# A change to a kernel

A Trainium2 kernel in Tile. Each change is traced through the code before it is run; then its result is given, and at the end why.

## The inputs

From the reference program:

~~~python
kernel_name = 'mk_conv_seq_d2_conv_nhwc256_87b617'
~~~

The reference program's inputs, by name, type and shape:

~~~text
x: float32 [4, 64, 64, 256]
L0_conv_norm_g: float32 [256]
L0_conv_norm_b: float32 [256]
L0_conv_in_proj_W: float32 [256, 768]
L0_conv_fwd_xproj_W: float32 [384, 64]
L0_conv_fwd_dt_W: float32 [48, 384]
L0_conv_fwd_dt_b: float32 [384]
L0_conv_fwd_A_log: float32 [384, 8]
L0_conv_fwd_D: float32 [384]
L0_conv_bwd_xproj_W: float32 [384, 64]
L0_conv_bwd_dt_W: float32 [48, 384]
L0_conv_bwd_dt_b: float32 [384]
L0_conv_bwd_A_log: float32 [384, 8]
L0_conv_bwd_D: float32 [384]
L0_conv_dw_kernel: float32 [3, 3, 1, 384]
L0_conv_pw_W: float32 [384, 384]
L0_conv_gate: float32 [384]
L0_conv_out_W: float32 [384, 256]
L0_conv_norm2_g: float32 [256]
L0_conv_norm2_b: float32 [256]
L0_conv_fuse_W1: float32 [256, 512]
L0_conv_fuse_b1: float32 [512]
L0_conv_fuse_W2: float32 [512, 256]
L0_conv_fuse_b2: float32 [256]
L1_conv_Wf: float32 [256, 32]
L1_conv_bf: float32 [32]
L1_conv_Wg: float32 [256, 32]
L1_conv_bg: float32 [32]
L1_conv_Wh: float32 [256, 256]
L1_conv_bh: float32 [256]
L1_conv_Wo: float32 [256, 256]
L1_conv_bo: float32 [256]
L1_conv_gamma: float32 [1]
~~~

## The kernel

This version passes the check below.

~~~python
from contextlib import ExitStack
import concourse.bass as bass
import concourse.tile as tile
from concourse import mybir
from concourse.masks import make_identity
from concourse._compat import with_exitstack
F32 = mybir.dt.float32
AF = mybir.ActivationFunctionType
ALU = mybir.AluOpType
AX = mybir.AxisListType
PSUM = bass.MemoryType.PSUM
DRAM = bass.MemoryType.DRAM
P = 128
DIM = 256
INNER = 384
NST = 8
RANK = 48
KD = DIM // P
KI = INNER // P
KF = 2 * DIM // P
VBUF = 6
ROWS = 8
TOK = 512
CK = DIM // 8
EPS = 1e-5
SHARE = 0.78
RATE = 5.65
_VECS = [
    ("norm_g", KD), ("norm_b", KD), ("norm2_g", KD), ("norm2_b", KD), ("fuse_b1", KF),
    ("dt_b_f", KI), ("dt_b_b", KI), ("D_f", KI), ("D_b", KI), ("gate", KI),
    ("A_f", KI * NST), ("A_b", KI * NST), ("dw", KI * 9), ("bh", KD), ("bf", 1), ("bg", 1), ("gamma", 1),
]
_AT, _n = {}, 0
for _k, _w in _VECS:
    _AT[_k] = (_n, _n + _w)
    _n += _w
NVEC = _n
@with_exitstack
def block_then_attention_kernel(
    ctx: ExitStack,
    tc: tile.TileContext,
    x: bass.AP,
    vecs: bass.AP,
    rows: bass.AP,
    w_in: bass.AP,
    w_x: bass.AP,
    w_dt: bass.AP,
    w_pw: bass.AP,
    w_out: bass.AP,
    w1: bass.AP,
    w2: bass.AP,
    w_f: bass.AP,
    w_g: bass.AP,
    w_h: bass.AP,
    w_o: bass.AP,
    out: bass.AP,
):
    nc = tc.nc
    B, H, W, _ = x.shape
    NBLK = H // ROWS
    N = H * W
    const = ctx.enter_context(tc.tile_pool(name="const", bufs=1))
    dram = ctx.enter_context(tc.tile_pool(name="dram", bufs=1, space=DRAM))
    x1d = [dram.tile([P, 4 * DIM], F32, name=f"x1d{i}") for i in range(B * NBLK)]
    gTd = [dram.tile([P // 2, TOK], F32, name=f"gTd{i}") for i in range(B * NBLK)]
    vod = [dram.tile([P, 4 * (DIM + 1)], F32, name=f"vod{i}") for i in range(B * NBLK)]
    ident = const.tile([P, P], F32, name="ident")
    make_identity(nc, ident)
    vec = const.tile([P, NVEC], F32, name="vec")
    nc.sync.dma_start(out=vec, in_=vecs)
    row = const.tile([P, 2, DIM], F32, name="row")
    nc.scalar.dma_start(out=row, in_=rows)
    def v(name, i=0, n=1):
        a = _AT[name][0] + i
        return vec[:, a : a + n]
    xv = x.rearrange("b (i wr t2) (wc t1) c -> b i t2 wr wc (t1 c)", t2=2, wr=ROWS // 2, t1=2)
    ov = out.rearrange("b (i wr t2) (wc t1) c -> b i t2 wr wc (t1 c)", t2=2, wr=ROWS // 2, t1=2)
    wp = ctx.enter_context(tc.tile_pool(name="w", bufs=1))
    win = wp.tile([P, KD, 2 * INNER], F32, name="win")
    nc.sync.dma_start(out=win, in_=w_in.rearrange("(k p) f -> p k f", p=P))
    wx = wp.tile([P, KI, P], F32, name="wx")
    nc.scalar.dma_start(out=wx, in_=w_x.rearrange("(k p) f -> p k f", p=P))
    wdt = wp.tile([P, INNER], F32, name="wdt")
    nc.scalar.dma_start(out=wdt, in_=w_dt)
    wpw = wp.tile([P, KI, INNER], F32, name="wpw")
    nc.sync.dma_start(out=wpw, in_=w_pw.rearrange("(k p) f -> p k f", p=P))
    wout = wp.tile([P, KI, DIM], F32, name="wout")
    nc.scalar.dma_start(out=wout, in_=w_out.rearrange("(k p) f -> p k f", p=P))
    wf1 = wp.tile([P, KD, 2 * DIM], F32, name="wf1")
    nc.sync.dma_start(out=wf1, in_=w1.rearrange("(k p) f -> p k f", p=P))
    wf2 = wp.tile([P, KF, DIM], F32, name="wf2")
    nc.scalar.dma_start(out=wf2, in_=w2.rearrange("(k p) f -> p k f", p=P))
    wfg = []
    for j in range(2):
        t = wp.tile([P, KD, P], F32, name=f"w_fg{j}")
        for h, src in ((j, w_f), (1 - j, w_g)):
            nc.scalar.dma_start(
                out=t[:, :, 64 * h : 64 * h + 64],
                in_=src.rearrange("(k p) f -> p k f", p=P)[:, :, 64 * h : 64 * h + 64],
            )
        wfg.append(t)
    one = ctx.enter_context(tc.tile_pool(name="one", bufs=1))
    two = ctx.enter_context(tc.tile_pool(name="two", bufs=2))
    three = ctx.enter_context(tc.tile_pool(name="three", bufs=3))
    st = ctx.enter_context(tc.tile_pool(name="st", bufs=4))
    vp = ctx.enter_context(tc.tile_pool(name="vp", bufs=VBUF))
    ps = ctx.enter_context(tc.tile_pool(name="ps", bufs=4, space=PSUM))
    pss = ctx.enter_context(tc.tile_pool(name="pss", bufs=1, space=PSUM))
    pso = ctx.enter_context(tc.tile_pool(name="pso", bufs=2, space=PSUM))
    NKC = N // P
    QB = 256
    NQ = N // QB
    NI = NKC // 4
    def bank():
        return ps.tile([P, TOK], F32, tag="ps", name="bank")
    b_in = wp.tile([P, 2 * KI], F32, name="b_in")
    b_f1 = wp.tile([P, KF], F32, name="b_f1")
    for wt, vb, vg, bt, nf in (
        (win, "norm_b", "norm_g", b_in, 2 * KI),
        (wf1, "norm2_b", "norm2_g", b_f1, KF),
    ):
        pb = bank()
        for f in range(nf):
            for k in range(KD):
                nc.tensor.matmul(
                    pb[:, f : f + 1], lhsT=wt[:, k, f * P : (f + 1) * P], rhs=v(vb, k),
                    start=(k == 0), stop=(k == KD - 1),
                )
        if bt is b_in:
            nc.vector.tensor_copy(bt, pb[:, :nf])
        else:
            nc.vector.tensor_tensor(bt, pb[:, :nf], v("fuse_b1", 0, KF), ALU.add)
        for k in range(KD):
            nc.vector.tensor_scalar(wt[:, k, :], wt[:, k, :], v(vg, k), None, ALU.mult)
    a_sc = wp.tile([P, 2, KI * NST], F32, name="a_sc")
    for d, name in enumerate(("A_f", "A_b")):
        nc.scalar.activation(a_sc[:, d, :], v(name, 0, KI * NST), AF.Exp)
    nc.vector.tensor_scalar(a_sc, a_sc, -1.0, None, ALU.mult)
    dsum = wp.tile([P, KI], F32, name="dsum")
    nc.vector.tensor_tensor(dsum, v("D_f", 0, KI), v("D_b", 0, KI), ALU.add)
    alpha = wp.tile([P, KI], F32, name="alpha")
    nc.scalar.activation(alpha, v("gate", 0, KI), AF.Sigmoid)
    half_a = wp.tile([P, KI], F32, name="half_a")
    nc.vector.tensor_scalar(half_a, alpha, 0.5, None, ALU.mult)
    one_a = wp.tile([P, KI], F32, name="one_a")
    nc.vector.tensor_scalar(one_a, alpha, -1.0, 1.0, ALU.mult, ALU.add)
    mhalf = wp.tile([P, 4], F32, name="mhalf")
    nc.gpsimd.memset(mhalf, -0.5)
    wv = wp.tile([P, KD, DIM], F32, name="wv")
    bv = wp.tile([P, DIM], F32, name="bv")
    wh = one.tile([P, KD, DIM], F32, tag="ff", name="wh")
    nc.sync.dma_start(out=wh, in_=w_h.rearrange("(k p) f -> p k f", p=P))
    wo = one.tile([P, KD, DIM], F32, tag="zs", name="wo")
    nc.scalar.dma_start(out=wo, in_=w_o.rearrange("(k p) f -> p k f", p=P))
    whT = one.tile([P, KD, DIM], F32, tag="yz", name="whT")
    for k in range(KD):
        pw = bank()
        for j in range(KD):
            nc.tensor.transpose(pw[:, j * P : (j + 1) * P], wh[:, j, k * P : (k + 1) * P], ident)
        nc.scalar.copy(whT[:, k, :], pw[:, :DIM])
    for j in range(KD):
        pw = bank()
        for k in range(KD):
            nc.tensor.matmul(
                pw[:, :DIM], lhsT=whT[:, k, j * P : (j + 1) * P], rhs=wo[:, k, :],
                start=(k == 0), stop=(k == KD - 1),
            )
        nc.vector.tensor_scalar(wv[:, j, :], pw[:, :DIM], v("gamma"), None, ALU.mult)
    bhw = one.tile([P, KD, P], F32, tag="y", name="bhw")
    for k in range(KD):
        nc.vector.tensor_copy(bhw[:, k, :], v("bh", k).to_broadcast([P, P]))
    pb = bank()
    for k in range(KD):
        nc.tensor.matmul(
            pb[:, :DIM], lhsT=bhw[:, k, :], rhs=wo[:, k, :], start=(k == 0), stop=(k == KD - 1)
        )
    nc.vector.tensor_tensor(bv, pb[:, :DIM], row[:, 1, :], ALU.add)
    nc.vector.tensor_scalar(bv, bv, v("gamma"), None, ALU.mult)
    xp = wp.tile([P, KI, ROWS + 2, W + 2], F32, name="xp")
    nc.gpsimd.memset(xp, 0.0)
    wide = [two.tile([P, 2 * TOK], F32, tag="pt", name="wide") for _ in range(2)]
    small = [vp.tile([P, 2 * (DIM + 1)], F32, tag="vt", name="small") for _ in range(3)]
    diags = [t[:, a : a + P] for t in wide for a in range(0, 2 * TOK, P)]
    diags += [t[:, a : a + P] for t in small for a in range(0, 4 * P, P)]
    for j in range(9 * KI):
        nc.vector.tensor_scalar(diags[j], ident, v("dw", j), None, ALU.mult)
    vst = wp.tile([P, 4, DIM + 1], F32, name="vst")
    nc.gpsimd.memset(vst, 1.0)
    nmws = []
    for i in range(4):
        t = wp.tile([P, P], F32, name=f"nmw{i}")
        nc.gpsimd.memset(t, 0.0)
        nmws.append(t)
    heads, steps, us, merged, gates, keys = {}, {}, {}, {}, {}, {}
    ready = {"head": -1, "halo": -1, "tail": -1, "image": 0}
    def layernorm(dst, src):
        stats = st.tile([P, 4, 6], F32, tag="stats", name="stats")
        mv = st.tile([P, 4, 2], F32, tag="mv", name="mv")
        for t in range(4):
            nc.vector.bn_stats(stats[:, t, :], src[:, t, :])
        for t in range(4):
            nc.vector.bn_aggr(mv[:, t, :], stats[:, t, :])
        ve = st.tile([P, 4], F32, tag="ve", name="ve")
        rstd = st.tile([P, 4], F32, tag="rstd", name="rstd")
        nc.gpsimd.tensor_scalar(ve, mv[:, :, 1], EPS, None, ALU.add)
        nc.gpsimd.tensor_tensor(rstd, ve, mhalf, ALU.pow)
        yield 2.5
        for t in range(4):
            nc.vector.tensor_scalar(
                dst[:, t, :], src[:, t, :], mv[:, t, 0:1], rstd[:, t : t + 1], ALU.subtract, ALU.mult
            )
        yield 2.5
    def to_channels(dst, src):
        for k in range(KD):
            pt = bank()
            for t in range(4):
                nc.tensor.transpose(pt[:, t * P : (t + 1) * P], src[:, t, k * P : (k + 1) * P], ident)
            nc.scalar.copy(dst[:, k, :], pt)
            yield 0.44
    def load_rows(dst, at):
        b, i = divmod(at, NBLK)
        for t2 in range(2):
            for wr in range(ROWS // 2):
                nc.sync.dma_start(
                    out=dst[wr * 32 : (wr + 1) * 32, 2 * t2 : 2 * t2 + 2, :].rearrange("p t c -> p (t c)"),
                    in_=xv[b, i, t2, wr],
                )
    def load_head(at):
        xt = one.tile([P, 4, DIM], F32, tag="norm", name="xt")
        load_rows(xt, at)
        heads[at] = xt
    def head(at):
        xt = heads.pop(at)
        yield from layernorm(xt, xt)
        xnT = two.tile([P, KD, TOK], F32, tag="xnT", name="xnT")
        yield from to_channels(xnT, xt)
        xc = three.tile([P, KI, TOK], F32, tag="xc", name="xc")
        for f in range(KI):
            pp = bank()
            for k in range(KD):
                nc.tensor.matmul(
                    pp, lhsT=win[:, k, f * P : (f + 1) * P], rhs=xnT[:, k, :],
                    start=(k == 0), stop=(k == KD - 1),
                )
            nc.scalar.activation(xc[:, f, :], pp, AF.Identity, bias=b_in[:, f : f + 1])
            yield 1.72
        heads[at] = xnT, xc
        ready["head"] = at
    def gate(at):
        xnT = heads[at][0]
        zs = one.tile([P, KI, TOK], F32, tag="zs", name="zs")
        for f in range(KI):
            pz = bank()
            for k in range(KD):
                nc.tensor.matmul(
                    pz, lhsT=win[:, k, INNER + f * P : INNER + (f + 1) * P], rhs=xnT[:, k, :],
                    start=(k == 0), stop=(k == KD - 1),
                )
            nc.scalar.activation(zs[:, f, :], pz, AF.Silu, bias=b_in[:, KI + f : KI + f + 1])
        gates[at] = zs
        yield 5.2
    def prepare(at):
        _, xc = heads[at]
        pj = bank()
        for k in range(KI):
            nc.tensor.matmul(pj, lhsT=wx[:, k, :], rhs=xc[:, k, :], start=(k == 0), stop=(k == KI - 1))
        proj = one.tile([P, TOK], F32, tag="proj", name="proj")
        nc.scalar.copy(proj, pj)
        yield 2.58
        pbc = ps.tile([P, 4, 2, 64], F32, tag="ps", name="pbc")
        for t in range(4):
            nc.tensor.transpose(pbc[:, t].rearrange("p d e -> p (d e)"), proj[:, t * P : (t + 1) * P], ident)
        bc = two.tile([P, 4, 2, 2 * NST], F32, tag="bc", name="bc")
        nc.vector.tensor_copy(bc, pbc[:, :, :, RANK:])
        cbn = st.tile([P, 8, NST], F32, tag="cbn", name="cbn")
        bc8 = bc.rearrange("p t d e -> p (t d) e")
        nc.vector.tensor_tensor(cbn, bc8[:, :, :NST], bc8[:, :, NST:], ALU.mult)
        cb = st.tile([P, 8], F32, tag="cb", name="cb")
        nc.vector.tensor_reduce(cb, cbn, AX.X, ALU.add)
        yield 1.1
        if at > 0:
            yield from gate(at - 1)
        dts = [two.tile([P, KI, TOK], F32, tag="dt", name="dt") for _ in range(2)]
        for f in range(KI):
            pds = [bank() for _ in range(2)]
            for d in range(2):
                nc.tensor.matmul(
                    pds[d], lhsT=wdt[64 * d : 64 * d + RANK, f * P : (f + 1) * P],
                    rhs=proj[64 * d : 64 * d + RANK, :], start=True, stop=True,
                )
            for d in range(2):
                nc.scalar.activation(
                    dts[d][:, f, :], pds[d], AF.Silu, bias=v("dt_b_b" if d else "dt_b_f", f)
                )
        steps[at] = bc, cb, dts, {}
        decays(at, 0, 0)
        yield 3.3
    def decays(at, n, d):
        _, _, dts, es = steps[at]
        e = three.tile([P, KI, 3 * P], F32, tag="e", name="e")
        lo = P * (1 - d)
        for f in range(KI):
            nc.scalar.activation(
                e[:, f, :], dts[d][:, f, lo : lo + 3 * P], AF.Exp,
                scale=a_sc[:, d, f * NST + n : f * NST + n + 1],
            )
        es[d, n] = e
    def inputs(at, d):
        _, xc = heads[at]
        dts = steps[at][2]
        u = two.tile([P, 4, INNER], F32, tag="u", name="u")
        for f in range(KI):
            uT = two.tile([P, TOK], F32, tag="uT", name="uT")
            nc.vector.tensor_tensor(uT, dts[d][:, f, :], xc[:, f, :], ALU.mult)
            pu = bank()
            for t in range(4):
                nc.tensor.transpose(pu[:, t * P : (t + 1) * P], uT[:, t * P : (t + 1) * P], ident)
            nc.scalar.copy(u[:, :, f * P : (f + 1) * P], pu.rearrange("p (t c) -> p t c", t=4))
            yield 1.04
        us[at, d] = u
    def scan(at, ensue):
        bc, cb, dts, es = steps[at]
        if at == 0:
            yield from inputs(at, 0)
        yield from inputs(at, 1)
        decays(at, 0, 1)
        u = us[at, 0], us[at, 1]
        y = one.tile([P, 4, INNER], F32, tag="y", name="y")
        for t in range(4):
            nc.scalar.activation(y[:, t, :], u[0][:, t, :], AF.Copy, scale=cb[:, 2 * t : 2 * t + 1])
        for t in range(4):
            nc.vector.scalar_tensor_tensor(
                y[:, t, :], u[1][:, t, :], cb[:, 2 * t + 1 : 2 * t + 2], y[:, t, :], ALU.mult, ALU.add
            )
            if t % 2:
                yield 1.1
        order = ((0, 1, 2, 3), (3, 2, 1, 0))
        hs = {}
        def turned(d, j):
            n, k = divmod(j, 3)
            off = (order[d][k + 1] - (1 - d)) * P
            pa = bank()
            for f in range(KI):
                nc.tensor.transpose(pa[:, f * P : (f + 1) * P], es[d, n][:, f, off : off + P], ident)
            return pa
        def decayed(d, j, pa):
            n, k = divmod(j, 3)
            t0 = order[d][k]
            p = three.tile([P, INNER], F32, tag="p", name="p")
            if k == 0:
                nc.vector.scalar_tensor_tensor(
                    p, pa[:, :INNER], bc[:, t0, d, n : n + 1], u[d][:, t0, :], ALU.mult, ALU.mult
                )
            else:
                nc.vector.tensor_tensor(p, pa[:, :INNER], hs[d], ALU.mult)
            return p
        def given(d, j, p):
            n, k = divmod(j, 3)
            t = order[d][k + 1]
            nc.vector.scalar_tensor_tensor(
                y[:, t, :], p, bc[:, t, d, NST + n : NST + n + 1], y[:, t, :], ALU.mult, ALU.add
            )
        def carried(d, j, p):
            n, k = divmod(j, 3)
            if k < 2:
                t = order[d][k + 1]
                hs[d] = three.tile([P, INNER], F32, tag="h", name="h")
                nc.vector.scalar_tensor_tensor(
                    hs[d], u[d][:, t, :], bc[:, t, d, n : n + 1], p, ALU.mult, ALU.add
                )
        pas = turned(0, 0), None
        for j in range(3 * NST + 1):
            n, k = divmod(j, 3)
            first, second = j < 3 * NST, j > 0
            if k == 2 and n + 1 < NST:
                decays(at, n + 1, 1)
            if k == 1 and n + 1 < NST:
                decays(at, n + 1, 0)
            p0 = decayed(0, j, pas[0]) if first else None
            p1 = decayed(1, j - 1, pas[1]) if second else None
            if first:
                given(0, j, p0)
                pas = (turned(0, j + 1) if j + 1 < 3 * NST else None), turned(1, j)
                yield 1.3
                carried(0, j, p0)
            if second:
                carried(1, j - 1, p1)
                given(1, j - 1, p1)
            yield 2.0
            if j == 3 * NST - 2:
                ensue = ensue()
            if j >= 3 * NST - 2:
                for cost in ensue:
                    yield cost
                    if j < 3 * NST and cost > 2.0:
                        break
        merged[at] = y
    def halo(at):
        i = at % NBLK
        xc = heads[at][1]
        if i == 0:
            nc.gpsimd.memset(xp[:, :, 0, :], 0.0)
        else:
            nc.scalar.copy(xp[:, :, 0, :], xp[:, :, ROWS, :])
        for f in range(KI):
            for t2 in range(2):
                nc.scalar.copy(
                    xp[:, f, 1 : ROWS + 1, 1 : W + 1].rearrange(
                        "p (wr t2) (wc t1) -> p t2 t1 wr wc", t2=2, t1=2
                    )[:, t2],
                    xc[:, f, t2 * 256 : (t2 + 1) * 256].rearrange("p (t1 wr wc) -> p t1 wr wc", t1=2, wr=ROWS // 2),
                )
        if i == NBLK - 1:
            nc.gpsimd.memset(xp[:, :, ROWS + 1, :], 0.0)
        else:
            xn = heads[at + 1][1]
            for t1 in range(2):
                nc.scalar.copy(
                    xp[:, :, ROWS + 1, 1 : W + 1].rearrange("p f (wc t1) -> p f t1 wc", t1=2)[:, :, t1],
                    xn[:, :, t1 * P : t1 * P + W // 2],
                )
    def merge(at):
        y = merged.pop(at)
        xc = heads[at][1]
        for f in range(KI):
            py = bank()
            for t in range(4):
                nc.tensor.transpose(py[:, t * P : (t + 1) * P], y[:, t, f * P : (f + 1) * P], ident)
            nc.vector.scalar_tensor_tensor(xc[:, f, :], xc[:, f, :], dsum[:, f : f + 1], py, ALU.mult, ALU.add)
            yield 1.1
    def depthwise(ydw, dense):
        for f in range(KI):
            if dense:
                pc = bank()
                for tap in range(9):
                    dy, dx = divmod(tap, 3)
                    nc.tensor.matmul(
                        pc, lhsT=diags[9 * f + tap], rhs=xp[:, f, dy : dy + ROWS, dx : dx + W],
                        start=(tap == 0), stop=(tap == 8),
                    )
                    if tap in (2, 5):
                        yield 2.6
                nc.scalar.copy(ydw[:, f, :], pc)
                yield 2.6
                continue
            o = ydw[:, f, :].rearrange("p (r c) -> p r c", r=ROWS)
            for tap in range(9):
                dy, dx = divmod(tap, 3)
                x_tap = xp[:, f, dy : dy + ROWS, dx : dx + W]
                w_tap = v("dw", 9 * f + tap)
                if tap == 0:
                    nc.vector.tensor_scalar(o, x_tap, w_tap, None, ALU.mult)
                else:
                    nc.vector.scalar_tensor_tensor(o, x_tap, w_tap, o, ALU.mult, ALU.add)
                if tap % 3 == 2:
                    yield 2.0
    def tail(at):
        b, i = divmod(at, NBLK)
        zs, s = gates.pop(at), heads.pop(at)[1]
        xo = one.tile([P, 4, DIM], F32, tag="xo", name="xo")
        load_rows(xo, at)
        ydw = one.tile([P, KI, TOK], F32, tag="ff", name="ydw")
        yield from depthwise(ydw, b == 0)
        if at + 1 < LAST:
            halo(at + 1)
            yield 0.0
        ready["halo"] = at + 1
        yz = one.tile([P, KI, TOK], F32, tag="yz", name="yz")
        for f in range(KI):
            pw = bank()
            for k in range(KI):
                nc.tensor.matmul(
                    pw, lhsT=wpw[:, k, f * P : (f + 1) * P], rhs=ydw[:, k, :],
                    start=(k == 0), stop=(k == KI - 1),
                )
            for t2 in range(2):
                nc.scalar.activation(
                    yz[:, f, t2 * 256 : (t2 + 1) * 256].rearrange("p (t1 wr wc) -> p t1 wr wc", t1=2, wr=ROWS // 2),
                    pw.rearrange("p (wr t2 wc t1) -> p t2 t1 wr wc", wr=ROWS // 2, t2=2, t1=2)[:, t2],
                    AF.Gelu,
                )
            yield 2.58
        for f in range(KI):
            nc.scalar.activation(yz[:, f, :], yz[:, f, :], AF.Copy, scale=one_a[:, f : f + 1])
        for f in range(KI):
            nc.vector.scalar_tensor_tensor(
                yz[:, f, :], s[:, f, :], half_a[:, f : f + 1], yz[:, f, :], ALU.mult, ALU.add
            )
            nc.vector.tensor_tensor(yz[:, f, :], yz[:, f, :], zs[:, f, :], ALU.mult)
            yield 1.3
        for t2 in range(2):
            po = ps.tile([P, 2, DIM], F32, tag="ps", name="po")
            for t1 in range(2):
                t = 2 * t2 + t1
                for k in range(KI):
                    nc.tensor.matmul(
                        po[:, t1, :], lhsT=yz[:, k, t * P : (t + 1) * P], rhs=wout[:, k, :],
                        start=(k == 0), stop=(k == KI - 1),
                    )
            nc.vector.tensor_tensor(xo[:, 2 * t2 : 2 * t2 + 2, :], po, xo[:, 2 * t2 : 2 * t2 + 2, :], ALU.add)
            yield 3.2
        h2 = one.tile([P, 4, DIM], F32, tag="norm", name="h2")
        yield from layernorm(h2, xo)
        for t in range(4):
            nc.gpsimd.tensor_tensor(xo[:, t, :], xo[:, t, :], row[:, 0, :], ALU.add)
        h2T = one.tile([P, KD, TOK], F32, tag="yz", name="h2T")
        yield from to_channels(h2T, h2)
        if at + 3 < LAST:
            load_head(at + 3)
        ff = one.tile([P, KF, TOK], F32, tag="ff", name="ff")
        for f in range(KF):
            pf = bank()
            for k in range(KD):
                nc.tensor.matmul(
                    pf, lhsT=wf1[:, k, f * P : (f + 1) * P], rhs=h2T[:, k, :],
                    start=(k == 0), stop=(k == KD - 1),
                )
            nc.scalar.activation(ff[:, f, :], pf, AF.Gelu, bias=b_f1[:, f : f + 1])
            yield 1.72
        for t2 in range(2):
            pq = ps.tile([P, 2, DIM], F32, tag="ps", name="pq")
            for t1 in range(2):
                t = 2 * t2 + t1
                for k in range(KF):
                    nc.tensor.matmul(
                        pq[:, t1, :], lhsT=ff[:, k, t * P : (t + 1) * P], rhs=wf2[:, k, :],
                        start=(k == 0), stop=(k == KF - 1),
                    )
            nc.vector.tensor_tensor(xo[:, 2 * t2 : 2 * t2 + 2, :], pq, xo[:, 2 * t2 : 2 * t2 + 2, :], ALU.add)
            yield 4.0
        nc.sync.dma_start(out=x1d[at], in_=xo.rearrange("p t c -> p (t c)"))
        ready["image"] = b
        yield 0.0
        if i == 0:
            keys[b] = two.tile([P, N // 2], F32, tag="fT", name="fT")
        xT = one.tile([P, KD, TOK], F32, tag="ff", name="xT")
        yield from to_channels(xT, xo)
        pf = bank()
        for k in range(KD):
            nc.tensor.matmul(pf, lhsT=wfg[i % 2][:, k, :], rhs=xT[:, k, :], start=(k == 0), stop=(k == KD - 1))
        r, g = 64 * (i % 2), 64 * (1 - i % 2)
        nc.scalar.activation(
            keys[b][r : r + 64, (i // 2) * TOK : (i // 2 + 1) * TOK], pf[r : r + 64, :],
            AF.Identity, bias=v("bf")[r : r + 64, :],
        )
        gst = two.tile([P, TOK], F32, tag="uT", name="gst")
        nc.scalar.activation(gst[g : g + 64, :], pf[g : g + 64, :], AF.Identity, bias=v("bg")[g : g + 64, :])
        nc.sync.dma_start(out=gTd[at], in_=gst[g : g + 64, :])
        yield 1.72
        for t in range(4):
            po = bank()
            for k in range(KD):
                nc.tensor.matmul(
                    po[:, :DIM], lhsT=xT[:, k, t * P : (t + 1) * P], rhs=wv[:, k, :],
                    start=(k == 0), stop=(k == KD - 1),
                )
            nc.vector.tensor_tensor(vst[:, t, :DIM], po[:, :DIM], bv, ALU.add)
            yield 1.2
        nc.sync.dma_start(out=vod[at], in_=vst.rearrange("p t c -> p (t c)"))
    LAST = B * NBLK
    def side(at):
        if at + 1 < LAST:
            yield from head(at + 1)
        if at > 0:
            yield from tail(at - 1)
            ready["tail"] = at - 1
        elif at == 0:
            halo(0)
            ready["halo"] = 0
            load_head(2)
    def first_layer():
        beside = []
        def more():
            while beside:
                cost = next(beside[0], None)
                if cost is not None:
                    return cost
                beside.pop(0)
            return None
        def drain(what, at):
            while ready[what] < at:
                cost = more()
                if cost is None:
                    break
                yield cost
        load_head(0)
        yield from head(0)
        load_head(1)
        yield from prepare(0)
        for at in range(LAST):
            beside.append(side(at))
            def ensue():
                if at + 1 < LAST:
                    yield from drain("head", at + 1)
                    yield from prepare(at + 1)
            credit = 0.0
            for cost in scan(at, ensue):
                yield cost
                credit += SHARE * cost
                while credit > 0.0:
                    cost = more()
                    if cost is None:
                        break
                    credit -= cost
                    yield cost
            yield from drain("halo", at)
            if at + 1 < LAST:
                yield from inputs(at + 1, 0)
            yield from merge(at)
        yield from drain("tail", LAST - 2)
        yield from gate(LAST - 1)
        yield from tail(LAST - 1)
        ready["tail"] = LAST - 1
    layer = first_layer()
    gqs, gas, vts = {}, {}, {}
    def load_queries(b, q):
        gq = three.tile([P, QB], F32, tag="gq", name="gq")
        for h in range(2):
            nc.sync.dma_start(
                out=gq[64 * h : 64 * h + 64, :], in_=gTd[b * NBLK + q // 2][:, (q % 2) * QB : (q % 2 + 1) * QB]
            )
        gqs[b, q] = gq
    def load_values(b, q, i):
        for h in range(2):
            vt = vp.tile([P, 2, DIM + 1], F32, tag="vt", name="vt")
            a = 2 * (i % 2) * (DIM + 1)
            nc.sync.dma_start(
                out=vt.rearrange("p t c -> p (t c)"),
                in_=vod[b * NBLK + 2 * (i // 2) + h][:, a : a + 2 * (DIM + 1)],
            )
            vts[b, q, i, h] = vt
    def largest(b, q):
        fT, gq = keys[b], gqs[b, q]
        for c in range(2):
            mx = st.tile([P, NBLK], F32, tag="mx", name="mx")
            for jj in range(NBLK // 2):
                for h in range(2):
                    r = 64 * h
                    p_s = bank()
                    nc.tensor.matmul(
                        p_s, lhsT=gq[r : r + 64, c * P : (c + 1) * P],
                        rhs=fT[r : r + 64, jj * TOK : (jj + 1) * TOK], start=True, stop=True,
                    )
                    nc.vector.reduce_max(mx[:, 2 * jj + h : 2 * jj + h + 1], p_s, axis=AX.X)
                if jj == NBLK // 2 - 1:
                    for r in (32, 96):
                        nc.vector.tensor_reduce(
                            nmws[2 * (q % 2) + c][:, r : r + 1], mx, AX.X, ALU.max, negate=True
                        )
                yield
    def with_largest(b, q):
        pm = bank()
        for c in range(2):
            nc.tensor.transpose(pm[:, c * P : (c + 1) * P], nmws[2 * (q % 2) + c], ident)
        ga = two.tile([P, QB], F32, tag="ga", name="ga")
        nc.vector.tensor_tensor(ga, pm[:, :QB], gqs.pop((b, q)), ALU.add)
        gas[b, q] = ga
    def scores(b, q, i):
        fT, ga = keys[b], gas[b, q]
        p_t = pss.tile([P, 2, 2, QB], F32, tag="pss", name="p_t")
        for s in range(2):
            at = (i // 2) * TOK + (2 * (i % 2) + s) * P
            for h in range(2):
                r = 64 * h
                nc.tensor.matmul(
                    p_t[:, h, s, :], lhsT=fT[r : r + 64, at : at + P], rhs=ga[r : r + 64, :],
                    start=True, stop=True,
                )
        e = two.tile([P, 2, 2, QB], F32, tag="pt", name="e")
        nc.scalar.activation(e, p_t, AF.Exp)
        return e
    debt = [0.0]
    def fill(us, last):
        debt[0] += us
        while debt[0] > 0:
            cost = next(layer, None) if ready["image"] <= last else None
            if cost is None:
                debt[0] = 0.0
                break
            debt[0] -= cost
    def until(at):
        while ready["tail"] < at and next(layer, None) is not None:
            pass
    def attend(b, q, e, after, later):
        i_x, t2 = divmod(q, 2)
        res = two.tile([P, 2, DIM], F32, tag="res", name="res")
        nc.sync.dma_start(
            out=res.rearrange("p t c -> p (t c)"),
            in_=x1d[b * NBLK + i_x][:, 2 * t2 * DIM : (2 * t2 + 2) * DIM],
        )
        if later:
            load_queries(*later)
            mx = largest(*later)
        acc = [pso.tile([P, TOK], F32, tag="pso", name="acc") for _ in range(2)]
        for i in range(NI):
            if i + 2 < NI:
                load_values(b, q, i + 2)
            elif after:
                load_values(*after, i + 2 - NI)
            if i < NI - 1:
                ahead = scores(b, q, i + 1)
            elif after:
                ahead = scores(*after, 0)
            if later:
                next(mx)
            for s in range(2):
                for h in range(2):
                    for c in range(2):
                        nc.tensor.matmul(
                            acc[c][:, : DIM + 1], lhsT=e[:, h, s, c * P : (c + 1) * P],
                            rhs=vts[b, q, i, h][:, s, :],
                            start=(i == 0 and s == 0 and h == 0), stop=(i == NI - 1 and s == 1 and h == 1),
                        )
                if s == 1 and i == 3 and after:
                    with_largest(*after)
                fill(RATE, b + 1)
            e = ahead if (after or i < NI - 1) else None
        for c in range(2):
            rg = st.tile([P, 1], F32, tag="rg", name="rg")
            nc.vector.reciprocal(rg, acc[c][:, DIM : DIM + 1])
            nc.vector.scalar_tensor_tensor(
                res[:, c, :], acc[c][:, :DIM], rg, res[:, c, :], ALU.mult, ALU.add
            )
        for wr in range(ROWS // 2):
            nc.sync.dma_start(
                out=ov[b, i_x, t2, wr], in_=res[wr * 32 : (wr + 1) * 32].rearrange("p t c -> p (t c)")
            )
        return e
    def ensuing(b, q, n):
        a = b * NQ + q + n
        return divmod(a, NQ) if a < B * NQ else None
    until(NBLK - 1)
    for i in range(2):
        load_values(0, 0, i)
    for q in range(2):
        load_queries(0, q)
        for _ in largest(0, q):
            fill(2 * RATE, 1)
    with_largest(0, 0)
    e = scores(0, 0, 0)
    for b in range(B):
        for q in range(NQ):
            later = ensuing(b, q, 2)
            if later and later[1] == 0:
                until((later[0] + 1) * NBLK - 1)
            e = attend(b, q, e, ensuing(b, q, 1), later)
def _chunks(a, n):
    import numpy as np
    a = np.asarray(a)
    return a.reshape(n, P, -1).transpose(1, 0, 2).reshape(P, -1)
def _layout(i):
    import numpy as np
    L0 = {k[8:]: np.asarray(v) for k, v in i.items() if k.startswith("L0_conv_")}
    L1 = {k[8:]: np.asarray(v) for k, v in i.items() if k.startswith("L1_conv_")}
    def twice(bias, extra):
        t = np.zeros((P, 1), np.float32)
        for r in (0, 64):
            t[r : r + CK, 0] = bias
            t[r + CK, 0] = extra
        return t
    def wide(w):
        t = np.zeros((DIM, P), np.float32)
        t[:, 0:CK] = w
        t[:, 64 : 64 + CK] = w
        return t
    cols = {
        "norm_g": _chunks(L0["norm_g"], KD),
        "norm_b": _chunks(L0["norm_b"], KD),
        "norm2_g": _chunks(L0["norm2_g"], KD),
        "norm2_b": _chunks(L0["norm2_b"], KD),
        "fuse_b1": _chunks(L0["fuse_b1"], KF),
        "dt_b_f": _chunks(L0["fwd_dt_b"], KI),
        "dt_b_b": _chunks(L0["bwd_dt_b"], KI),
        "D_f": _chunks(L0["fwd_D"], KI),
        "D_b": _chunks(L0["bwd_D"], KI),
        "gate": _chunks(L0["gate"], KI),
        "A_f": _chunks(L0["fwd_A_log"], KI),
        "A_b": _chunks(L0["bwd_A_log"], KI),
        "dw": _chunks(L0["dw_kernel"].reshape(9, INNER).T, KI),
        "bh": _chunks(L1["bh"], KD),
        "bf": twice(L1["bf"], 1.0),
        "bg": twice(L1["bg"], 0.0),
        "gamma": np.broadcast_to(L1["gamma"].reshape(1, 1), (P, 1)),
    }
    w_dt = np.zeros((P, INNER), np.float32)
    w_dt[0:RANK] = L0["fwd_dt_W"]
    w_dt[64 : 64 + RANK] = L0["bwd_dt_W"]
    return {
        "x": np.asarray(i["x"]),
        "vecs": np.concatenate([cols[k] for k, _ in _VECS], axis=1),
        "rows": np.broadcast_to(np.stack([L0["fuse_b2"], L1["bo"]])[None], (P, 2, DIM)),
        "w_in": L0["in_proj_W"],
        "w_x": np.concatenate([L0["fwd_xproj_W"], L0["bwd_xproj_W"]], axis=1),
        "w_dt": w_dt,
        "w_pw": L0["pw_W"],
        "w_out": L0["out_W"],
        "w1": L0["fuse_W1"],
        "w2": L0["fuse_W2"],
        "w_f": wide(L1["Wf"]),
        "w_g": wide(L1["Wg"]),
        "w_h": L1["Wh"],
        "w_o": L1["Wo"],
    }
def kernel(**inputs):
    import numpy as _np
    import concourse.bacc as _bacc
    import concourse.tile as _tile
    from concourse import mybir as _mybir
    from concourse.bass_utils import run_bass_kernel_spmd as _run
    nc = _bacc.Bacc("TRN2", target_bir_lowering=False, num_devices=1)
    arrays, args = {}, []
    for name, a in _layout(inputs).items():
        a = _np.ascontiguousarray(a)
        arrays[f"in_{name}_dram"] = a
        args.append(
            nc.dram_tensor(f"in_{name}_dram", a.shape, _mybir.dt.from_np(a.dtype), kind="ExternalInput").ap()
        )
    shape = inputs["x"].shape
    args.append(nc.dram_tensor("out_0_dram", shape, _mybir.dt.float32, kind="ExternalOutput").ap())
    with _tile.TileContext(nc) as tc:
        block_then_attention_kernel(tc, *args)
    r = _run(nc, [arrays], core_ids=[0])
    return r.results[0]["out_0_dram"]
~~~

## The check

Each version is built for the chip and then run in the instruction-level simulator with its race detector on. The run must end, and the outputs must be finite and agree with the reference within bounds. A version can fail by a data race, a semaphore race, a deadlock, NaN or inf, wrong values, a read of memory that it has not written, or a refusal by the build. The simulator fills memory that was never written with NaN and refuses most reads of bytes that still belong to an earlier tile. Tile gives a tile its slot at its first write; tiles of one tag take their slots in the order in which the code first writes them, while other ready work may be reordered; a deadlock over slots is found when the kernel is built.

## Change 1, to the kernel above

~~~diff
--- before.py
+++ after.py
@@ -18,13 +18,15 @@
 KD = DIM // P
 KI = INNER // P
 KF = 2 * DIM // P
-VBUF = 6
+VBUF = 4
 ROWS = 8
 TOK = 512
 CK = DIM // 8
 EPS = 1e-5
-SHARE = 0.78
-RATE = 5.65
+CONV = 9, 16
+TAPS = 0.75
+SHARE = 0.65
+RATE = 5.1
 _VECS = [
     ("norm_g", KD), ("norm_b", KD), ("norm2_g", KD), ("norm2_b", KD), ("fuse_b1", KF),
     ("dt_b_f", KI), ("dt_b_b", KI), ("D_f", KI), ("D_b", KI), ("gate", KI),
@@ -178,12 +180,6 @@
     nc.vector.tensor_scalar(bv, bv, v("gamma"), None, ALU.mult)
     xp = wp.tile([P, KI, ROWS + 2, W + 2], F32, name="xp")
     nc.gpsimd.memset(xp, 0.0)
-    wide = [two.tile([P, 2 * TOK], F32, tag="pt", name="wide") for _ in range(2)]
-    small = [vp.tile([P, 2 * (DIM + 1)], F32, tag="vt", name="small") for _ in range(3)]
-    diags = [t[:, a : a + P] for t in wide for a in range(0, 2 * TOK, P)]
-    diags += [t[:, a : a + P] for t in small for a in range(0, 4 * P, P)]
-    for j in range(9 * KI):
-        nc.vector.tensor_scalar(diags[j], ident, v("dw", j), None, ALU.mult)
     vst = wp.tile([P, 4, DIM + 1], F32, name="vst")
     nc.gpsimd.memset(vst, 1.0)
     nmws = []
@@ -191,8 +187,8 @@
         t = wp.tile([P, P], F32, name=f"nmw{i}")
         nc.gpsimd.memset(t, 0.0)
         nmws.append(t)
-    heads, steps, us, merged, gates, keys = {}, {}, {}, {}, {}, {}
-    ready = {"head": -1, "halo": -1, "tail": -1, "image": 0}
+    heads, steps, us, merged, gates, convs, keys = {}, {}, {}, {}, {}, {}, {}
+    ready = {"head": -1, "conv": -1, "pw": -1, "yz": -1, "tail": -1, "image": 0}
     def layernorm(dst, src):
         stats = st.tile([P, 4, 6], F32, tag="stats", name="stats")
         mv = st.tile([P, 4, 2], F32, tag="mv", name="mv")
@@ -278,8 +274,6 @@
         cb = st.tile([P, 8], F32, tag="cb", name="cb")
         nc.vector.tensor_reduce(cb, cbn, AX.X, ALU.add)
         yield 1.1
-        if at > 0:
-            yield from gate(at - 1)
         dts = [two.tile([P, KI, TOK], F32, tag="dt", name="dt") for _ in range(2)]
         for f in range(KI):
             pds = [bank() for _ in range(2)]
@@ -292,9 +286,11 @@
                 nc.scalar.activation(
                     dts[d][:, f, :], pds[d], AF.Silu, bias=v("dt_b_b" if d else "dt_b_f", f)
                 )
+        yield 3.3
+        if at > 0:
+            yield from gate(at - 1)
         steps[at] = bc, cb, dts, {}
         decays(at, 0, 0)
-        yield 3.3
     def decays(at, n, d):
         _, _, dts, es = steps[at]
         e = three.tile([P, KI, 3 * P], F32, tag="e", name="e")
@@ -318,7 +314,7 @@
             nc.scalar.copy(u[:, :, f * P : (f + 1) * P], pu.rearrange("p (t c) -> p t c", t=4))
             yield 1.04
         us[at, d] = u
-    def scan(at, ensue):
+    def scan(at, beside, ensue):
         bc, cb, dts, es = steps[at]
         if at == 0:
             yield from inputs(at, 0)
@@ -346,13 +342,13 @@
         def decayed(d, j, pa):
             n, k = divmod(j, 3)
             t0 = order[d][k]
-            p = three.tile([P, INNER], F32, tag="p", name="p")
+            p = pa[:, :INNER]
             if k == 0:
                 nc.vector.scalar_tensor_tensor(
-                    p, pa[:, :INNER], bc[:, t0, d, n : n + 1], u[d][:, t0, :], ALU.mult, ALU.mult
+                    p, p, bc[:, t0, d, n : n + 1], u[d][:, t0, :], ALU.mult, ALU.mult
                 )
             else:
-                nc.vector.tensor_tensor(p, pa[:, :INNER], hs[d], ALU.mult)
+                nc.vector.tensor_tensor(p, p, hs[d], ALU.mult)
             return p
         def given(d, j, p):
             n, k = divmod(j, 3)
@@ -368,31 +364,35 @@
                 nc.vector.scalar_tensor_tensor(
                     hs[d], u[d][:, t, :], bc[:, t, d, n : n + 1], p, ALU.mult, ALU.add
                 )
-        pas = turned(0, 0), None
-        for j in range(3 * NST + 1):
+        turns = [(d, j) for j in range(3 * NST) for d in range(2)]
+        pa = turned(*turns[0])
+        credit = 0.0
+        for i, (d, j) in enumerate(turns):
             n, k = divmod(j, 3)
-            first, second = j < 3 * NST, j > 0
-            if k == 2 and n + 1 < NST:
-                decays(at, n + 1, 1)
-            if k == 1 and n + 1 < NST:
-                decays(at, n + 1, 0)
-            p0 = decayed(0, j, pas[0]) if first else None
-            p1 = decayed(1, j - 1, pas[1]) if second else None
-            if first:
-                given(0, j, p0)
-                pas = (turned(0, j + 1) if j + 1 < 3 * NST else None), turned(1, j)
-                yield 1.3
-                carried(0, j, p0)
-            if second:
-                carried(1, j - 1, p1)
-                given(1, j - 1, p1)
-            yield 2.0
-            if j == 3 * NST - 2:
+            if d == 0 and k > 0 and n + 1 < NST:
+                decays(at, n + 1, k - 1)
+            if (d, j) == (0, CONV[0]):
+                convolve(at - 1, 27)
+            if (d, j) == (0, CONV[1]):
+                yield from beside(at)
+                halo(at)
+                conv[at] = depthwise(at)
+            p = decayed(d, j, pa)
+            if i + 1 < len(turns):
+                pa = turned(*turns[i + 1])
+            given(d, j, p)
+            carried(d, j, p)
+            credit += TAPS
+            while credit > 0.0:
+                credit -= 1.0
+                convolve(at if j >= CONV[1] else at - 1, 1)
+            yield 1.65
+            if i == len(turns) - 5:
                 ensue = ensue()
-            if j >= 3 * NST - 2:
+            if i >= len(turns) - 5:
                 for cost in ensue:
                     yield cost
-                    if j < 3 * NST and cost > 2.0:
+                    if i + 1 < len(turns) and cost > 2.0:
                         break
         merged[at] = y
     def halo(at):
@@ -428,43 +428,37 @@
                 nc.tensor.transpose(py[:, t * P : (t + 1) * P], y[:, t, f * P : (f + 1) * P], ident)
             nc.vector.scalar_tensor_tensor(xc[:, f, :], xc[:, f, :], dsum[:, f : f + 1], py, ALU.mult, ALU.add)
             yield 1.1
-    def depthwise(ydw, dense):
-        for f in range(KI):
-            if dense:
-                pc = bank()
-                for tap in range(9):
-                    dy, dx = divmod(tap, 3)
-                    nc.tensor.matmul(
-                        pc, lhsT=diags[9 * f + tap], rhs=xp[:, f, dy : dy + ROWS, dx : dx + W],
-                        start=(tap == 0), stop=(tap == 8),
-                    )
-                    if tap in (2, 5):
-                        yield 2.6
-                nc.scalar.copy(ydw[:, f, :], pc)
-                yield 2.6
-                continue
+    def depthwise(at):
+        ydw = one.tile([P, KI, TOK], F32, tag="ydw", name="ydw")
+        for f in range(KI):
             o = ydw[:, f, :].rearrange("p (r c) -> p r c", r=ROWS)
             for tap in range(9):
                 dy, dx = divmod(tap, 3)
                 x_tap = xp[:, f, dy : dy + ROWS, dx : dx + W]
                 w_tap = v("dw", 9 * f + tap)
                 if tap == 0:
-                    nc.vector.tensor_scalar(o, x_tap, w_tap, None, ALU.mult)
+                    nc.gpsimd.tensor_scalar(o, x_tap, w_tap, None, ALU.mult)
                 else:
-                    nc.vector.scalar_tensor_tensor(o, x_tap, w_tap, o, ALU.mult, ALU.add)
-                if tap % 3 == 2:
-                    yield 2.0
+                    tmp = one.tile([P, ROWS, W], F32, tag="tap", name="tmp")
+                    nc.gpsimd.tensor_scalar(tmp, x_tap, w_tap, None, ALU.mult)
+                    nc.gpsimd.tensor_tensor(o, o, tmp, ALU.add)
+                yield
+        convs[at] = ydw
+        ready["conv"] = at
+    conv = {}
+    def convolve(at, n):
+        while n > 0 and at in conv:
+            if next(conv[at], "end") == "end":
+                del conv[at]
+            n -= 1
     def tail(at):
         b, i = divmod(at, NBLK)
+        while ready["conv"] < at:
+            yield None
+        ydw = convs.pop(at)
         zs, s = gates.pop(at), heads.pop(at)[1]
         xo = one.tile([P, 4, DIM], F32, tag="xo", name="xo")
         load_rows(xo, at)
-        ydw = one.tile([P, KI, TOK], F32, tag="ff", name="ydw")
-        yield from depthwise(ydw, b == 0)
-        if at + 1 < LAST:
-            halo(at + 1)
-            yield 0.0
-        ready["halo"] = at + 1
         yz = one.tile([P, KI, TOK], F32, tag="yz", name="yz")
         for f in range(KI):
             pw = bank()
@@ -480,6 +474,7 @@
                     AF.Gelu,
                 )
             yield 2.58
+        ready["pw"] = at
         for f in range(KI):
             nc.scalar.activation(yz[:, f, :], yz[:, f, :], AF.Copy, scale=one_a[:, f : f + 1])
         for f in range(KI):
@@ -488,6 +483,7 @@
             )
             nc.vector.tensor_tensor(yz[:, f, :], yz[:, f, :], zs[:, f, :], ALU.mult)
             yield 1.3
+        ready["yz"] = at
         for t2 in range(2):
             po = ps.tile([P, 2, DIM], F32, tag="ps", name="po")
             for t1 in range(2):
@@ -558,59 +554,53 @@
             yield 1.2
         nc.sync.dma_start(out=vod[at], in_=vst.rearrange("p t c -> p (t c)"))
     LAST = B * NBLK
-    def side(at):
-        if at + 1 < LAST:
-            yield from head(at + 1)
-        if at > 0:
-            yield from tail(at - 1)
-            ready["tail"] = at - 1
-        elif at == 0:
-            halo(0)
-            ready["halo"] = 0
-            load_head(2)
+    def stream():
+        yield from head(1)
+        load_head(2)
+        for at in range(LAST):
+            if at + 2 < LAST and at == 0:
+                yield from head(2)
+            yield from tail(at)
+            ready["tail"] = at
+            if at > 0 and at + 2 < LAST:
+                yield from head(at + 2)
     def first_layer():
-        beside = []
-        def more():
-            while beside:
-                cost = next(beside[0], None)
-                if cost is not None:
-                    return cost
-                beside.pop(0)
-            return None
+        side = stream()
         def drain(what, at):
             while ready[what] < at:
-                cost = more()
-                if cost is None:
-                    break
-                yield cost
+                cost = next(side, None)
+                if cost is not None:
+                    yield cost
+        def beside(at):
+            yield from drain("head", min(at + 1, LAST - 1))
+            yield from drain("pw", at - 1)
         load_head(0)
         yield from head(0)
         load_head(1)
         yield from prepare(0)
+        credit = 0.0
         for at in range(LAST):
-            beside.append(side(at))
             def ensue():
                 if at + 1 < LAST:
-                    yield from drain("head", at + 1)
+                    yield from drain("yz", at - 1)
                     yield from prepare(at + 1)
-            credit = 0.0
-            for cost in scan(at, ensue):
+            for cost in scan(at, beside, ensue):
                 yield cost
                 credit += SHARE * cost
                 while credit > 0.0:
-                    cost = more()
+                    cost = next(side, None)
                     if cost is None:
+                        credit = min(credit, 3.0)
                         break
                     credit -= cost
                     yield cost
-            yield from drain("halo", at)
             if at + 1 < LAST:
                 yield from inputs(at + 1, 0)
             yield from merge(at)
-        yield from drain("tail", LAST - 2)
+        convolve(LAST - 1, 27)
+        yield from drain("yz", LAST - 2)
         yield from gate(LAST - 1)
-        yield from tail(LAST - 1)
-        ready["tail"] = LAST - 1
+        yield from drain("tail", LAST - 1)
     layer = first_layer()
     gqs, gas, vts = {}, {}, {}
     def load_queries(b, q):
~~~

### Trace

1. Hunks in order.
   - `VBUF` goes from 6 to 4 (tag "vt"). `CONV`, `TAPS` and new `SHARE`/`RATE` appear.
   - The diagonal matrices borrowed from "pt" and "vt" are removed.
   - `convs` and new `ready` keys appear.
   - `prepare` calls `gate(at - 1)` after the dt work.
   - `decayed` writes its product back into the PSUM bank, so tag "p" goes.
   - The scan loop becomes 48 turns, with `beside`, `halo` and `convolve` inside.
   - `depthwise` becomes a GpSimd generator with tags "ydw" and "tap".
   - `tail` waits on `ready["conv"]`.
   - `side(at)` becomes one `stream()`, with head(2) ahead of tail(0).
   - `first_layer` is rewritten around `drain`.

2. Space. Added per partition: ydw 3*512*4 = 6144 bytes, tap 8*W*4 = 2048 at W = 64. Removed: "p" 3*1536 = 4608, and "vt" 2*2056 = 4112. The net is 528 bytes less, so growth is no concern.

3. PSUM operands. `nc.vector.tensor_tensor(p, p, hs[d], ALU.mult)` has one PSUM tensor input and one in SBUF. The k == 0 form reads p in PSUM and u in SBUF; `given` reads p and y; `carried` reads u and p. The Trainium skill's page on PSUM allows VectorE one PSUM tensor input and 4-byte writes, which all of these keep. The next transpose goes to a different live tile, hence another bank. Legal.

4. GpSimd taps. x_tap, w_tap, o and tmp are all in SBUF. tmp is rewritten each tap under tag "tap" with one slot; its read by the add is issued before the next write. Tile supplies that wait.

5. Does "vt" with 4 slots lock up? At iteration i, `load_values(b, q, i + 2)` is written before the matmuls that read pair i. Four tiles are live, so the load waits. The pair-i matmuls need e, acc and vt(i), none of which comes from the load; they can be scheduled first and free the slots. Slower, no cycle.

6. Tag "e", three slots. Order is (0,0), (1,0), (0,1), (1,1). The fourth is made at j=2, d=0 (i=4); the last read of the first, `turned(0, 2)`, was issued at i=3. In the middle, `decays(at, 2, 0)` at j=4 takes the slot of (1,0), last read at i=4. At the end, the last decay is at j=20, and `ensue` starts at i=43, so the "dt" tiles have been fully read too. Holds.

7. Convolution order. `depthwise(at)` needs 28 calls to reach `ready["conv"] = at`. Scan(at) gives about 12 from i=32 to 47; scan(at+1) gives about 13 before j=9, then `convolve(at - 1, 27)` finishes it. So tail(at) starts after merge(at). `halo(at)` at j=16 comes after the old convolution, and `drain("pw", at - 1)` puts the old ydw reads first. xp and ydw are ordered. The drains cannot spin for ever on `yield None`, because conv(at-1) is ready at j=9, before j=16.

8. Tag "xc", three slots. The stream is head(1), head(2), tail(0), tail(1), head(3), and so on. head(3) takes the slot of xc(0), whose last read is in tail(0), already issued. Fine.

9. Tag "xnT", two slots: `xnT = two.tile([P, KD, TOK], F32, tag="xnT", name="xnT")`. Who reads xnT(at) last? `gate(at)`, through `xnT = heads[at][0]`, called from prepare(at+1). For at ≥ 1, head(at+2) follows tail(at), which follows prepare(at+1), so the slot's reads are already issued.
   The first trip differs: `if at + 2 < LAST and at == 0: yield from head(2)` runs before tail(0). xnT(0) and xnT(1) fill both slots, and xnT(2) needs xnT(0)'s. gate(0) is issued in prepare(1), which `ensue` starts at i=43 of scan(0).

10. Does head(2) really come before i=43? One head costs 5.0 + 2*0.44 + 3*1.72 = 11.04, so two cost 22.1. With `SHARE = 0.65` that takes about 34 of scan cost. Scan(0) spends 6.24 in inputs and 2.2 on y, then 1.65 a turn: about i=15. The whole of head(2) is issued some 28 turns before gate(0). The passing code's `side(1)` started head(2) only in scan(1), after gate(0).

11. Is the early write merely a wait, as in step 5? In `to_channels`, `pt = bank()` is filled by transposes, and `nc.scalar.copy(dst[:, k, :], pt)` is the first write of xnT(2). It waits for the release of xnT(0), hence for gate(0)'s matmuls. Two ps banks stay held by the two copies. Next comes head(2)'s `pp = bank()`, whose first write is a matmul with `rhs=xnT[:, k, :]`, unable to run before the copy. Tiles of tag "ps" are first written in code order, so every later bank, including the remaining `turned` banks of scan(0), prepare(1)'s pj and gate(0)'s `pz = bank()`, comes after this pp.

12. The circle: xnT(2) copy → release of xnT(0) → gate(0) matmul into pz → first write of head(2)'s pp, earlier in tag "ps" → xnT(2). Reordering other ready work cannot break it, since each link is a data dependence, a slot release or the order within one tag. The vt case of step 5 lacked the return link; this one has it.

13. Remaining: "zs" has one slot, and `drain("yz", at - 1)` precedes gate(at), so its reads are issued. "norm" for load_head(2) follows head(1)'s reads. "u" is reused only after the scan. These close.

14. Weighing: the circle over xnT and ps depends on code order alone, stands in the first scan and precedes any run. Nothing else found competes. The forecast is a slot deadlock reported while the kernel is built.

Verdict before the run: it deadlocks (chance of passing: 4 in 100).

### Result

The version deadlocked.

~~~text
DeadlockException: Deadlock detected!
Tile xo_2160 (needed by I-2161, InstDMACopy from kernel.py::220) is waiting for a slot of tag 'xo' (without tag= or offset=, a tile's tag is its name) of pool 'one' (bufs=1); all of that tag's slots are held by xo_1358.
Tile xnT_628 (needed by I-634, InstTensorCopy from kernel.py::214) is waiting for a slot of tag 'xnT' (without tag= or offset=, a tile's tag is its name) of pool 'two' (bufs=2); all of that tag's slots are held by xnT_326, xnT_483.
Tile e_706 (needed by I-707, InstActivation from kernel.py::299) is waiting for a slot of tag 'e' (without tag= or offset=, a tile's tag is its name) of pool 'three' (bufs=3); all of that tag's slots are held by e_608, e_635, e_686.
Tile ydw_1544 (needed by I-1545, InstTensorScalarPtr from kernel.py::440) is waiting for a slot of tag 'ydw' (without tag= or offset=, a tile's tag is its name) of pool 'one' (bufs=1); all of that tag's slots are held by ydw_863.
Tile tmp_1582 (needed by I-1583, InstTensorScalarPtr from kernel.py::443) is waiting for a slot of tag 'tap' of pool 'one' (bufs=1); all of that tag's slots are held by tmp_1569.
If the tiles on a line above must be live at the same time, raise bufs= for their tag or give some of them another tag.
  line 810, in kernel: with _tile.TileContext(nc) as tc:
~~~

## Trying a fix

Step 12 found this circle: xnT_628, needed by I-634, is head(2)'s, and xnT_326 and xnT_483 are those of head(0) and head(1). The same early-write slip awaits on "norm": tail(0) loads xt(3), yet tail(1) writes h2 before head(3) reads xt(3).

~~~diff
--- before.py
+++ after.py
@@ -559,10 +559,10 @@
         load_head(2)
         for at in range(LAST):
-            if at + 2 < LAST and at == 0:
-                yield from head(2)
+            while at not in gates:
+                yield None
+            if at + 2 < LAST:
+                yield from head(at + 2)
             yield from tail(at)
             ready["tail"] = at
-            if at > 0 and at + 2 < LAST:
-                yield from head(at + 2)
     def first_layer():
         side = stream()
~~~

head(at + 2) now follows gate(at), so the reads of xnT(at) are issued, and precedes tail(at), so xt(at + 2) is read before h2 takes "norm". xc(at - 1) was finished by tail(at - 1). The new wait could spin in drain, but prepare(at) runs gate(at - 1) before scan(at) asks for head(at + 1), and the last gate precedes the last drain. No tile is added. A hidden SBUF or simulator fault remains possible. Chance of passing: 84 in 100.

The patched version passed the check.

The run confirms that the new order builds and passes. It was not run on a chip. The patch cures both circles: the wait on `gates` serves "xnT", and head(at + 2) ahead of tail(at) serves "norm". No run tested either half alone, so the "norm" circle rests on the code. It gives up starting head(2) early in scan(0), which the change had set out to do. The GpSimd taps and PSUM products stay.

## Why change 1 failed

A tile's first write waits for every use of the tile whose slot it takes. A use that the code issues later is safe only if nothing puts it behind that write. Here the order of first writes in tag "ps" does put it there, a link that the message does not name.

Before the change, `side(1)` started head(2) only in scan(1), after gate(0), and `side(2)` ran head(3) ahead of tail(1), so the reads of both xnT(0) and xt(3) came first.

The single slot of "norm" falls under the same rule. `load_head(at + 3)` inside tail(at) claims it, so nothing may put the reads of xt(at + 3) in head(at + 3) behind the first write of h2 in tail(at + 1). In the failing order the transposes of head(3), which read xt(3), take "ps" banks behind those that read h2.

On a chip. The build stops while the instructions are being ordered, so no program exists and nothing reaches a chip.

The trace in hindsight. The forecast was right, and steps 9, 11 and 12 decided it.

Step 10 is false in "some 28 turns before gate(0)". `ensue` starts at turn 43 but breaks on costs above 2.0: 2.58 ends turn 43, 3.3 ends turn 44, and gate(0) is issued at turn 45. That is about 30 turns after 15, and the order is unchanged.

Step 13 is also false in "These close", and step 14 in "Nothing else found competes" rests on it. Step 13 checks "norm" only for load_head(2) and misses xt(3) against the h2 of `tail(1)`.

The patched version keeps four "vt" slots, the PSUM products and the GpSimd taps, so its pass settles steps 3 to 5 for this check.

To carry over. When interleaved generators are reordered, find the last reader of each rotating tile and confirm it is issued before the tile that reuses the slot. If it is not, check whether a shared tag such as the PSUM banks makes that reader wait behind the blocked tile's own consumer.
